# A change to a kernel

A Trainium2 kernel in raw Bass. Each change is traced through the code before it is run; then its result is given, and at the end why.

## The inputs

From the reference program:

~~~python
kernel_name = 'mk_xattn_seq_d2_seqx_r4_8c29da'
~~~

The reference program's inputs, by name, type and shape:

~~~text
x: float32 [2, 512, 320]
ctx_768: float32 [2, 1024, 192]
L0_xattn_w_q: float32 [320, 320]
L0_xattn_w_k: float32 [192, 320]
L0_xattn_w_v: float32 [192, 320]
L0_xattn_w_k_dis: float32 [192, 320]
L0_xattn_w_v_dis: float32 [192, 320]
L0_xattn_w_out: float32 [320, 320]
L0_xattn_b_out: float32 [320]
L1_xattn_Wq: float32 [320, 320]
L1_xattn_Wk: float32 [192, 320]
L1_xattn_Wv: float32 [192, 320]
L1_xattn_Wo: float32 [320, 320]
L1_xattn_bo: float32 [320]
~~~

## The kernel

This version passes the check below. Parts that the changes do not touch are left out, as marked.

~~~python
import concourse.bass as bass
import numpy as np
from concourse import mybir
from contextlib import ExitStack
ALU = mybir.AluOpType
ACT = mybir.ActivationFunctionType
AX = mybir.AxisListType
F32 = mybir.dt.float32
BF16 = mybir.dt.bfloat16
F32R = mybir.dt.float32r
def two_layer_cross_attention(nc, x, ctx_768, w_q0, w_k0, w_v0, w_kd0, w_vd0, w_out0, b_out0,
                              w_q1, w_k1, w_v1, w_o1, b_o1, out):
    B, SQ, DM = x.shape
    SK, DC = ctx_768.shape[1:]
    P = 128
    NT = B * SQ // P
    TB = NT // B
    NKT = SK // P
    H0, D0, NS, TOK = 8, 40, 3, 16
    SETS = (0, SK - TOK, TOK)
    KEY0 = NS * TOK
    COL0 = H0 * KEY0
    H1, D1, GH = 20, 16, 4
    GW = GH * D1
    GB = H1 // GH
    NG = B * GB
    CH = [(0, 128), (128, 128), (256, 64)]
    CC = [(0, 128), (128, 64)]
    HC = [(0, 3), (3, 3), (6, 2)]
    NPAIR = [(0, 0), (0, 1), (0, 2), (1, 0), (1, 1), (2, 0)]
    STK = len(NPAIR) * D1
    PB = 3
    BUF = 3
    LEAD = 12
    UNITS = GH * TB * 2
    MAX_BANK = [[0, 1, 0], [1, 0, 7, 1], [0, 7, 1, 0, 7], [1, 0, 7, 1], [0, 7, 1, 0], [1, 0, 1], [0, 1, 7, 0, 1], [7, 0, 1, 7]]
    PLACE = [sum(len(m) for m in MAX_BANK[:kt]) for kt in range(NKT)]
    KT_LEAD = PLACE.index(UNITS - LEAD)
    BANK_AT = sum(MAX_BANK, [])
    assert len(BANK_AT) == UNITS
    FREED_BY = []
    for at in range(UNITS):
        FREED_BY.append(next(d for d in range(1, UNITS + 1) if BANK_AT[at - d] == BANK_AT[at]))
    TAIL_BANK = (0, 1, 3, 4)
    k_parts = nc.dram_tensor("k_parts", [3, B * DM, SK], BF16, kind="Internal").ap()
    q_parts = nc.dram_tensor("q_parts", [3, B * DM, SQ], BF16, kind="Internal").ap()
    with ExitStack() as ctx:
        def sb(name, shape, dt=F32):
            return ctx.enter_context(nc.sbuf_tensor(name, shape, dt))
        def passing(*tensors):
            with ExitStack() as place:
                return [place.enter_context(nc.sbuf_tensor(name, shape, F32)) for name, shape in tensors]
        def sem(name):
            return ctx.enter_context(nc.semaphore(name))
        ident_f = sb("ident_f", [P, P])
        ident_b = sb("ident_b", [P, P], BF16)
        xs = sb("xs", [P, NT, DM])
        (cs,) = passing(("cs", [P, B * NKT, DC]))
        xTl, wq1l = passing(("xTl", [P, 2, B * SQ]), ("wq1l", [P, 3, DM]))
# ... lines 60 to 83 left out
        U = sb("U", [P, B, 3, DM])
        d0 = sb("d0", [P, 3, COL0])
        max0 = sb("max0", [P, 2, H0 * NS])
        sum0 = sb("sum0", [P, 2, H0 * NS])
        rec0 = sb("rec0", [P, 2, H0 * NS])
        (wo1,) = passing(("wo1", [P, 3, DM]))
        parts = sb("parts", [P, PB, 3, 512], BF16)
        rest = sb("rest", [P, 2, 512])
        x0Tl, wq0h, wq0l = passing(("x0Tl", [P, 2, B * SQ]), ("wq0h", [P, 3, DM]), ("wq0l", [P, 3, DM]))
        _, cTl = passing(("KS_first_buffers", [P, (BUF - 1) * GH * SK // 2]), ("cTl", [P, 1, B * SK]))
        KS = sb("KS", [P, BUF, GH, SK], BF16)
        QS = sb("QS", [P, BUF, GH, SQ], BF16)
        q0T = QS[:, :, :, :].rearrange("p a b c -> p (a b c)").bitcast(F32).rearrange(
            "p (c t) -> p c t", c=3)
        V = sb("V", [P, NG, NKT, GW])
        VS = sb("VS", [P, BUF, NKT, GH, 2 * D1])
        vs = VS[:, :, :, :, :].rearrange("p a k h d -> p (a k h d)")
# ... lines 101 to 107 left out
        pT = pr[:, nk + nv:nk + nv + 2 * COL0].rearrange("p (r n) -> p r n", r=2)
        o_rec = sb("o_rec", [P, TB * GH])
        mx = sb("mx", [P, BUF, UNITS])
        neg = sb("neg", [P, TB * GH])
        neg_r = sb("neg_r", [P, TB * GH])
        one = sb("one", [P, TB * GH])
        neg_p = sb("neg_p", [P, 3, GH, TB], BF16)
        mT = sb("mT", [3 * GH, SQ], BF16)
        ps = ctx.enter_context(nc.psum_tensor("ps", [P, 8, 512], F32))
        x_in = [sem(f"x_in{b}") for b in range(B)]
        c_in = [sem(f"c_in{b}") for b in range(B)]
        wq0_in, wkv0_in, wout0_in = sem("wq0_in"), sem("wkv0_in"), sem("wout0_in")
        wq1_in, wk1_in, wv1_in, wo1_in, bias_in = sem("wq1_in"), sem("wk1_in"), sem("wv1_in"), sem("wo1_in"), sem("bias_in")
        id_step, id_ready, mask_step, mask_ready = sem("id_step"), sem("id_ready"), sem("mask_step"), sem("mask_ready")
        zero_ready, ones_ready = sem("zero_ready"), sem("ones_ready")
# ... lines 123 to 132 left out
        x1T_mm, x1T_copied, x1b_done = sem("x1T_mm"), sem("x1T_copied"), sem("x1b_done")
        cT_low, x1T_low, w_high, w_low = sem("cT_low"), sem("x1T_low"), sem("w_high"), sem("w_low")
        proj_mm, v_copied = sem("proj_mm"), sem("v_copied")
        hi_done, rest_done, mid_done, lo_done = sem("hi_done"), sem("rest_done"), sem("mid_done"), sem("lo_done")
        stored = [sem(f"stored{k}") for k in range(B * 9)]
        stack_in = [sem(f"stack_in{j}") for j in range(BUF)]
        v_staged, max_mm, max_done = sem("v_staged"), sem("max_mm"), sem("max_done")
        neg_made, neg_step, neg_done, mT_mm, turned_read, m_in = sem("neg_made"), sem("neg_step"), sem("neg_done"), sem("mT_mm"), sem("turned_read"), sem("m_in")
        s_mm, exp_done, pv_mm = sem("s_mm"), sem("exp_done"), sem("pv_mm")
        o_copied, oT_mm, o_rec_done, o_norm = sem("o_copied"), sem("oT_mm"), sem("o_rec_done"), sem("o_norm")
        fT_mm, fT_copied, fT_low, fin_mm, fin_added, out_done = sem("fT_mm"), sem("fT_copied"), sem("fT_low"), sem("fin_mm"), sem("fin_added"), sem("out_done")
# ... lines 144 to 146 left out
        STEPS = NT + 4
        k0, k1, v0 = k_units[0], k_units[1], v_units[0]
        plan = [k0[0:1] + v0[0:1], k0[1:2] + v0[1:2], k0[2:3] + v0[2:3], k0[3:4], k0[4:5], k0[5:6],
                [], [], q_units[0], v0[3:4] + k1[0:1], v0[4:5], v0[5:6]]
# ... lines 151 to 158 left out
        AHEAD_BANK = [n % 2 for n in range(done)] + [TAIL_BANK[n % len(TAIL_BANK)] for n in range(len(ahead_units) - done)]
        BANK_BEFORE = [max([m for m in range(n) if AHEAD_BANK[m] == AHEAD_BANK[n]], default=None) for n in range(len(ahead_units))]
        tail = []
# ... lines 162 to 166 left out
        TURN = 2 + next(n for n, (_, units) in enumerate(tail) if (0, UNITS - 1) in units)
        assert TURN < len(tail)
        f_tail = sum(len(step) for step in plan)
        order = [u for step in plan for u in step] + late
        split_no = {u: k for k, u in enumerate(u for u in order if u[0] != "v")}
        PROJ = (5, 6, 7)
        block = ctx.enter_context(nc.Block())
        def group_index(g):
            return g if isinstance(g, int) else g.with_bounds(min_val=0, max_val=NG - 1)
        def xT_bank(u):
            return u if u < 3 else u + 1
        def q0_bank(w):
            return (w + 3 if w < 3 else w + 6) % 4
        split_weights = [(wq0, wq0h, wq0l, 2, wq0_in), (wk1, wk1h, wk1l, 1, wk1_in), (wv1, wv1h, wv1l, 1, wv1_in), (wq1, wq1h, wq1l, 2, wq1_in),
                         (wo1, wo1h, wo1l, 2, wo1_in)]
        def products(w_cols, wh, wl, x_cols, xh, xl):
            whole = wh.shape[1] - 1
            rows = CH[2][1]
            pairs = []
            for k in range(whole):
                pairs += [(wh[:, k, w_cols], xh[:, k, x_cols]), (wh[:, k, w_cols], xl[:, k, x_cols]), (wl[:, k, w_cols], xh[:, k, x_cols])]
            pairs += [(wh[:, whole, w_cols], xh[:, whole, x_cols]), (wl[0:rows, whole, w_cols], xh[0:rows, whole, x_cols])]
            return [(a.bitcast(F32R), b.bitcast(F32R)) for a, b in pairs]
        def outputs_over_sums(g, o):
            dst = attn[:, :, bass.ds(group_index(g), 1), :].rearrange("p q o (h d) -> p q (o h) d", d=D1)
            o = o.rearrange("p (m c) -> p m c", c=2 * D1)[:, :, 0:D1].rearrange("p (q h) d -> p q h d", q=TB)
            return dst, o, o_rec[:, :].rearrange("p (q h) -> p q h", q=TB).unsqueeze(3).to_broadcast([P, TB, GH, D1])
        def load_weight(eng, dst, w, rows, s):
            whole, rest = w.shape[0] // rows, w.shape[0] % rows
            eng.dma_start(dst[0:rows, 0:whole, :], w[0:whole * rows, :].rearrange("(c p) n -> p c n", p=rows)).then_inc(s, 16)
            eng.dma_start(dst[0:rest, whole, :], w[whole * rows:, :]).then_inc(s, 16)
        @block.sync
        def _(sp):
# ... lines 200 to 209 left out
            def store(u):
                k = split_no[u]
                sp.wait_ge(lo_done, k + 1)
                r = k % PB
                if u[0] == "q":
                    r0, n = CH[u[2]]
                    dst = q_parts[:, u[1] * DM + r0:u[1] * DM + r0 + n, :].rearrange("a r n -> r a n")
                    sp.dma_start(dst, parts[0:n, r, :, :]).then_inc(stored[k], 16)
                else:
                    r0, n = CH[u[2]]
                    dst = k_parts[:, u[1] * DM + r0:u[1] * DM + r0 + n, u[3] * 512:u[3] * 512 + 512].rearrange("a r n -> r a n")
                    sp.dma_start(dst, parts[0:n, r, :, :]).then_inc(stored[k], 16)
            def load(g, j, stack, scratch, parts_of):
                for n, a in enumerate(parts_of):
                    v = scratch[a, bass.ds(group_index(g) * GW, GW), :].rearrange("(h d) n -> d h n", d=D1)
                    sp.dma_start(stack[n * D1:n * D1 + D1, j, :, :], v).then_inc(stack_in[j], 16)
            def load_k(g, j):
                load(g, j, KS, k_parts, [pk for _, pk in NPAIR])
            def load_q(g, j):
                load(g, j, QS, q_parts, [pq for pq, _ in NPAIR])
            def scratch_written(units):
                for u in units:
                    sp.wait_ge(stored[split_no[u]], 16)
            for u in k_units[0]:
                store(u)
            scratch_written(k_units[0])
            load_k(0, 0)
            load_k(1, 1)
            store(q_units[0][0])
            store(q_units[0][1])
            scratch_written(q_units[0][0:1])
            sp.wait_ge(s0_mm, NT)
            load_q(0, 0)
            for u in q_units[0][2:]:
# ... lines 244 to 248 left out
            scratch_written(q_units[0][1:] + k_units[1] + q_units[1])
            def max_rows(g, j):
                sp.wait_ge(turned_read, 2 * g if not isinstance(g, int) or g else 1)
                sp.dma_start(QS[STK:STK + 3, j, :, :], mT[:, :]).then_inc(m_in, 16)
            max_rows(0, 0)
            with sp.Fori(0, NG // BUF) as i:
                for j in range(BUF):
                    g = i * BUF + j
                    if j < BUF - 1:
                        sp.wait_ge(s_mm, g * 16 + 1)
                        load_k(g + 2, (j + 2) % BUF)
                        load_q(g + 2, (j + 2) % BUF)
                    else:
                        with sp.If(i < NG // BUF - 1):
                            sp.wait_ge(s_mm, g * 16 + 1)
                            load_k(g + 2, (j + 2) % BUF)
                            load_q(g + 2, (j + 2) % BUF)
# ... lines 266 to 271 left out
        def _(pool):
            def diagonal(m, done):
                pool.affine_select(out=m, in_=m, compare_op=ALU.not_equal, fill=1.0, base=0,
                                   pattern=[[-1, P]], channel_multiplier=1).then_inc(done, 1)
            pool.memset(ident_f[:, :], 0.0).then_inc(id_step, 1)
            pool.memset(ident_b[:, :], 0.0).then_inc(id_step, 1)
            pool.memset(mask_k[:, :], 1.0).then_inc(mask_step, 1)
            pool.wait_ge(id_step, 2)
            diagonal(ident_f[:, :], id_ready)
            diagonal(ident_b[:, :], id_ready)
            mk = mask_k[:, :].rearrange("p (h k) -> p h k", h=3)
            mv = mask_v[:, :].rearrange("p (h k) -> p h k", h=3)
            pool.wait_ge(mask_step, 1)
# ... lines 285 to 289 left out
            pool.wait_ge(mask_step, 3)
            pool.tensor_scalar(mask_v[:, :], mask_k[:, :], 0.5, None, ALU.mult).then_inc(mask_step, 1)
            pool.wait_ge(mask_step, 4)
            pool.tensor_scalar(mv[:, :, TOK:2 * TOK], mk[:, :, TOK:2 * TOK], 1.0, None, ALU.mult).then_inc(mask_ready, 1)
            pool.memset(v0bd, 0.0).then_inc(zero_ready, 1)
            pair_of_ones = float(np.array([0x3F803F80], np.uint32).view(np.float32)[0])
            pool.memset(one[:, :], 1.0).then_inc(ones_ready, 1)
            for b in range(B):
                pool.wait_ge(x_in[b], 16)
                pool.wait_ge(xT_mm, 3 * b + 3)
# ... lines 300 to 302 left out
            pool.wait_ge(w_low, 2 * len(split_weights))
            pool.memset(VS[:, :, :, :, :], 1.0).then_inc(ones_ready, 1)
            pool.wait_ge(q0_mm, 3 * B)
            pool.wait_ge(mask_ready, 1)
            pool.wait_ge(zero_ready, 1)
            pool.wait_ge(xb_done, B)
            pool.wait_ge(ones_ready, 2)
            pool.memset(KS[STK:STK + 3, 0:BUF - 1, :, :].rearrange("p a b c -> p (a b c)").bitcast(F32), pair_of_ones).then_inc(ones_ready, 1)
            pool.wait_ge(ones_ready, 3)
            def split(u):
                if u[0] == "v":
                    return
                k = split_no[u]
                n = CH[u[2]][1]
                pool.wait_ge(mid_done, k + 1)
                pool.tensor_tensor(parts[0:n, k % PB, 2, :], rest[0:n, k % 2, :], parts[0:n, k % PB, 1, :],
                                   ALU.subtract).then_inc(lo_done, 1)
            for s in range(STEPS):
                if 1 <= s <= NT:
                    t = s - 1
                    pool.wait_ge(rec0_done, t + 1)
                    e = d0[:, t % 3, :].rearrange("p (g k) -> p g k", k=TOK)
                    rb = rec0[:, t % 2, :].unsqueeze(2).to_broadcast([P, H0 * NS, TOK])
                    pool.tensor_tensor(e, e, rb, ALU.mult).then_inc(norm0_done, 1)
                for u in plan[s - 1] if s else []:
                    split(u)
                if 4 <= s < NT + 4:
                    t = s - 4
                    pool.wait_ge(x1T_mm, t + 1)
                    pool.tensor_tensor(xs[:, t, :], xs[:, t, :], bias1[:, :], ALU.add).then_inc(x1b_done, 1)
            for u in plan[-1]:
                split(u)
            def stage_v(g, j):
                src = V[:, bass.ds(group_index(g), 1), :, :].rearrange("p o k (h d) -> p (o k) h d", h=GH)
                pool.tensor_copy(VS[:, j, :, :, 0:D1], src).then_inc(v_staged, 1)
            def neg_parts(g):
                pool.wait_ge(neg_made, g + 1)
                pool.wait_ge(mT_mm, g)
                pv = [neg_p[:, a, :, :].rearrange("p h q -> p (h q)") for a in range(3)]
                pool.tensor_tensor(pv[0], neg[:, :], one[:, :], ALU.mult).then_inc(neg_step, 1)
                pool.wait_ge(neg_step, g * 3 + 1)
                pool.tensor_tensor(neg_r[:, :], neg[:, :], pv[0], ALU.subtract).then_inc(neg_step, 1)
                pool.wait_ge(neg_step, g * 3 + 2)
                pool.tensor_tensor(pv[1], neg_r[:, :], one[:, :], ALU.mult).then_inc(neg_step, 1)
                pool.wait_ge(neg_step, g * 3 + 3)
                pool.tensor_tensor(pv[2], neg_r[:, :], pv[1], ALU.subtract).then_inc(neg_done, 1)
            def divide(g):
                pool.wait_ge(o_rec_done, g + 1)
                pool.tensor_tensor(*outputs_over_sums(g, o_turned[:, :]), ALU.mult).then_inc(o_norm, 1)
            pool.wait_ge(ones_ready, 3)
            for u, _ in tail:
                split(u)
            neg_parts(0)
            pool.wait_ge(v_copied, B * NKT)
            stage_v(0, 0)
            pool.wait_ge(v_staged, 1)
            pool.memset(KS[STK:STK + 3, BUF - 1, :, :].rearrange("p b c -> p (b c)").bitcast(F32), pair_of_ones).then_inc(ones_ready, 1)
            pool.wait_ge(ones_ready, 4)
            with pool.Fori(0, NG // BUF) as i:
                for j in range(BUF):
                    g = i * BUF + j
# ... lines 364 to 373 left out
        def _(act):
# ... lines 375 to 378 left out
            def copy_q0(b, c0, c1):
                for c in range(c0, c1):
                    w = 3 * b + c
                    n = HC[c][1] * D0
                    act.wait_ge(q0_mm, w + 1)
                    act.copy(q0T[0:n, c, b * SQ:(b + 1) * SQ], ps[0:n, q0_bank(w), :]).then_inc(q0_copied, 1)
            def copy_context(v):
                qd, c = v // 2, v % 2
                n = CC[c][1]
                act.wait_ge(cT_mm, v + 1)
                act.copy(cT[0:n, c, qd * 512:qd * 512 + 512].bitcast(F32R), ps[0:n, 4 + v % 4, :]).then_inc(cT_copied, 1)
            def weight_high(w, high, low, whole, w_in):
                n = CH[2][1]
                act.wait_ge(w_in, 32)
                act.copy(high[:, 0:whole, :].bitcast(F32R), w[:, 0:whole, :]).then_inc(w_high, 1)
                act.copy(high[0:n, whole, :].bitcast(F32R), w[0:n, whole, :]).then_inc(w_high, 1)
                act.copy(high[n:2 * n, whole, :].bitcast(F32R), w[0:n, whole, :]).then_inc(w_high, 1)
            def x_transposed(b):
                for c, (_, n) in enumerate(CH):
                    act.wait_ge(xT_mm, 3 * b + c + 1)
                    act.copy(x0T[0:n, c, b * SQ:(b + 1) * SQ].bitcast(F32R), ps[0:n, xT_bank(3 * b + c), :]).then_inc(x_high, 1)
# ... lines 400 to 415 left out
            for y in range(3 * B):
                b, k = y // 3, y % 3
                act.wait_ge(u_mm, y + 1)
                act.copy(U[:, b, k, :], ps[:, 6 + y % 2, 0:DM]).then_inc(u_copied, 1)
            behind = []
            def second_part():
                while behind:
                    k, n = behind.pop(0)
                    act.wait_ge(rest_done, k + 1)
                    act.copy(parts[0:n, k % PB, 1, :], rest[0:n, k % 2, :]).then_inc(mid_done, 1)
            def take(u, f):
                if len(behind) == 2 or f >= f_tail:
                    second_part()
                act.wait_ge(proj_mm, f + 1)
                if u[0] == "v":
                    g0 = u[1] * GB
                    act.copy(V[:, g0:g0 + GB, u[2], :], ps[:, PROJ[f % 3], 0:DM].rearrange("p (g n) -> p g n", g=GB)).then_inc(v_copied, 1)
                    return
                k = split_no[u]
                n = CH[u[2]][1]
                if k >= PB:
                    act.wait_ge(stored[k - PB], 16)
                act.copy(parts[0:n, k % PB, 0, :], ps[0:n, PROJ[f % 3], :]).then_inc(hi_done, 1)
                behind.append((k, n))
            def mT_copy(g, bank=7):
                act.wait_ge(mT_mm, g + 1)
                if not isinstance(g, int):
                    act.wait_ge(m_in, g * 16)
                act.copy(mT[:, :], ps[:, bank, :].bitcast(BF16)[0:3 * GH, 0:SQ]).then_inc(turned_read, 1)
            f = 0
            for s in range(STEPS):
                if s < NT:
                    act.wait_ge(sub0_done, s + 1)
                    act.activation(d0[:, s % 3, :], d0[:, s % 3, :], ACT.Exp, scale=float(D0) ** -0.5).then_inc(exp0_done, 1)
                second_part()
                if 2 <= s < NT + 2:
                    t = s - 2
                    act.wait_ge(pT_mm, t + 1)
# ... lines 454 to 469 left out
            def exp_pair(g, kt, p):
                n = g * 16 + (2 * kt + p)
                act.wait_ge(s_mm, n + 1)
                if kt >= 2:
                    act.wait_ge(pv_mm, g * NKT + (kt - 1))
                act.activation(probs[:, (2 * kt + p) % 4, :, :], ps[:, 2 + 2 * p:4 + 2 * p, :], ACT.Exp,
                               scale=float(D1) ** -0.5).then_inc(exp_done, 1)
            def copy_o(g):
                act.wait_ge(pv_mm, g * NKT + NKT)
                act.copy(o_raw[:, :], ps[:, 6, :]).then_inc(o_copied, 1)
            def copy_turned(g):
                act.wait_ge(oT_mm, g + 1)
                act.copy(o_turned[:, :], ps[:, 7, :]).then_inc(turned_read, 1)
            def copy_final(t):
                act.wait_ge(fT_mm, t + 1)
                if t >= 2:
                    act.wait_ge(fin_mm, t - 1)
                bk = 0 if t < TB else 2 + t % 2
                act.copy(oT[:, t % 2, 0:2, :].bitcast(F32R), ps[:, bk, 0:2 * P].rearrange("p (c n) -> p c n", c=2)).then_inc(fT_copied, 1)
                act.copy(oT[0:64, t % 2, 2, :].bitcast(F32R), ps[0:64, bk, 2 * P:3 * P]).then_inc(fT_copied, 1)
# ... lines 490 to 527 left out
        def _(dve):
            def x_transposed(b):
                for c, (_, n) in enumerate(CH):
                    cols = slice(b * SQ, (b + 1) * SQ)
                    low = x0Tl[:, c, cols] if c < 2 else x0T[n:2 * n, 2, cols]
                    dve.wait_ge(x_high, 3 * b + c + 1)
                    dve.tensor_tensor(low.bitcast(F32R), ps[0:n, xT_bank(3 * b + c), :], x0T[0:n, c, cols], ALU.subtract).then_inc(x_low, 1)
            def weight_low(m):
                w, high, low, whole, _ = split_weights[m]
                n = CH[2][1]
                dve.wait_ge(w_high, 3 * m + 3)
                dve.tensor_tensor(low[:, 0:whole, :].bitcast(F32R), w[:, 0:whole, :], high[:, 0:whole, :], ALU.subtract).then_inc(w_low, 1)
                dve.tensor_tensor(low[0:n, whole, :].bitcast(F32R), w[0:n, whole, :], high[0:n, whole, :], ALU.subtract).then_inc(w_low, 1)
# ... lines 541 to 569 left out
            def leave_rest(u, f):
                if u[0] == "v":
                    return
                k = split_no[u]
                n = CH[u[2]][1]
                dve.wait_ge(hi_done, k + 1)
                if k >= 2:
                    dve.wait_ge(lo_done, k - 1)
                dve.tensor_tensor(rest[0:n, k % 2, :], ps[0:n, PROJ[f % 3], :], parts[0:n, k % PB, 0, :],
                                  ALU.subtract).then_inc(rest_done, 1)
            def maximum(g, j, u, bank):
                n = g * UNITS + u
                dve.wait_ge(max_mm, n + 1)
                dve.tensor_reduce(mx[:, j, u:u + 1], ps[:, bank, :], AX.X, ALU.max).then_inc(max_done, 1)
            def negate(g, j):
                dve.wait_ge(max_done, g * UNITS + UNITS)
                dve.wait_ge(neg_done, g)
                dve.tensor_reduce(neg[:, :], mx[:, j, :].rearrange("p (m h) -> p m h", h=2), AX.X, ALU.max,
                                  negate=True).then_inc(neg_made, 1)
            f = 0
            for s in range(STEPS):
# ... lines 591 to 630 left out
            def invert_sums(g, o, read):
                dve.wait_ge(*read)
                dve.reciprocal(o_rec[:, :], o.rearrange("p (m c) -> p m c", c=2 * D1)[:, :, D1]).then_inc(o_rec_done, 1)
# ... lines 634 to 644 left out
                    def maxima():
                        for n, bank in enumerate(MAX_BANK[kt]):
                            maximum(g + ahead - j, ahead % BUF, (PLACE[kt] + n + LEAD) % UNITS, bank)
# ... lines 648 to 664 left out
            def final_low(t):
                bank = ps[:, 0 if t < TB else 2 + t % 2, :]
                dve.wait_ge(fT_copied, 2 * t + 2)
                dve.tensor_tensor(oTl[:, t % 2, :, :].bitcast(F32R), bank[:, 0:2 * P].rearrange("p (c n) -> p c n", c=2),
                                  oT[:, t % 2, 0:2, :], ALU.subtract).then_inc(fT_low, 1)
                dve.tensor_tensor(oT[64:P, t % 2, 2, :].bitcast(F32R), bank[0:64, 2 * P:3 * P], oT[0:64, t % 2, 2, :],
                                  ALU.subtract).then_inc(fT_low, 1)
            def final(t):
                dve.wait_ge(fin_mm, t + 1)
                dve.wait_ge(x1b_done, t + 1)
                bk = 1 if t < TB else 4 + t % 2
                dve.tensor_tensor(xs[:, t, :], ps[:, bk, 0:DM], xs[:, t, :], ALU.add).then_inc(fin_added, 1)
# ... lines 677 to 691 left out
        def _(pe):
            def mm_chain(dst, pairs, s=None):
                for n, (l, r) in enumerate(pairs):
                    m = pe.matmul(dst, l, r, start=(n == 0), stop=(n == len(pairs) - 1))
                if s is not None:
                    m.then_inc(s, 1)
                return m
            pe.wait_ge(id_ready, 1)
            def turn_x(b):
                pe.wait_ge(x_in[b], 16)
                for c, (r0, n) in enumerate(CH):
                    u = 3 * b + c
                    for k in range(TB):
                        m = pe.transpose(ps[0:n, xT_bank(u), k * P:(k + 1) * P], xs[:, b * TB + k, r0:r0 + n], ident_f[:, :])
                    m.then_inc(xT_mm, 1)
            def queries0(b, c0, c1):
                pe.wait_ge(w_low, 2)
                pe.wait_ge(x_low, 3 * b + 3)
                if b:
                    pe.wait_ge(q0_copied, 3)
                for c in range(c0, c1):
                    h0, nh = HC[c]
                    mm_chain(ps[0:nh * D0, q0_bank(3 * b + c), :],
                             products(slice(h0 * D0, (h0 + nh) * D0), wq0h, wq0l, slice(b * SQ, (b + 1) * SQ), x0T, x0Tl), q0_mm)
# ... lines 716 to 719 left out
            def turn_context(v):
                qd, c = v // 2, v % 2
                r0, n = CC[c]
                pe.wait_ge(c_in[qd // 2], 16)
                if v >= 4:
                    pe.wait_ge(cT_low, v - 3)
                for k in range(4):
                    m = pe.transpose(ps[0:n, 4 + v % 4, k * P:(k + 1) * P], cs[:, qd * 4 + k, r0:r0 + n], ident_f[:, :])
                m.then_inc(cT_mm, 1)
# ... lines 729 to 754 left out
            def evacuated(u):
                if u[0] == "v":
                    pe.wait_ge(v_copied, u[1] * NKT + u[2] + 1)
                else:
                    pe.wait_ge(rest_done, split_no[u] + 1)
            def project(u, f):
                bank = PROJ[f % 3]
                pe.wait_ge(w_low, 2 * len(split_weights))
                pe.wait_ge(cT_low, 8)
                if f >= 3:
                    evacuated(order[f - 3])
                if u[0] == "k":
                    _, b, c, h = u
                    r0, n = CH[c]
                    keys = slice(b * SK + h * 512, b * SK + h * 512 + 512)
                    mm_chain(ps[0:n, bank, :], products(slice(r0, r0 + n), wk1h, wk1l, keys, cT, cTl), proj_mm)
                elif u[0] == "v":
                    _, b, t = u
                    pairs = products(slice(0, DM), wv1h, wv1l, slice(b * SK + t * P, b * SK + (t + 1) * P), cT, cTl)
                    mm_chain(ps[:, bank, 0:DM], [(x_part, w_part) for w_part, x_part in pairs], proj_mm)
                else:
                    _, b, c = u
                    r0, n = CH[c]
                    pe.wait_ge(x1T_low, 2 * TB * (b + 1))
                    mm_chain(ps[0:n, bank, :], products(slice(r0, r0 + n), wq1h, wq1l, slice(b * SQ, (b + 1) * SQ), xT, xTl), proj_mm)
            def max_scores(j, u, bank):
                h, qt, half = u // (2 * TB), u // 2 % TB, u % 2
                pe.matmul(ps[:, bank, :], QS[0:STK, j, h, qt * P:(qt + 1) * P], KS[0:STK, j, h, half * 512:half * 512 + 512],
                          start=True, stop=True).then_inc(max_mm, 1)
            per_load = 16 * 2 * len(NPAIR)
            def max_ahead(units):
                for g, m in units:
                    k = g * UNITS + m
                    if k == 0:
                        pe.wait_ge(sub0_done, NT)
                    if m == 0:
                        pe.wait_ge(stack_in[g], per_load)
                    if k == AHEAD_BANK.index(3):
                        pe.wait_ge(x1_added, NT)
                    if k == AHEAD_BANK.index(4):
                        pe.wait_ge(x1T_low, 2 * NT)
                    if BANK_BEFORE[k] is not None:
                        pe.wait_ge(max_done, BANK_BEFORE[k] + 1)
                    max_scores(g, m, AHEAD_BANK[k])
# ... lines 799 to 836 left out
            def neg_rows(g, bank=7):
                pe.wait_ge(neg_done, g + 1)
                for qt in range(TB):
                    m = pe.transpose(ps[:, bank, :].bitcast(BF16)[0:3 * GH, qt * P:(qt + 1) * P], neg_p[:, :, :, qt], ident_b[:, :])
                m.then_inc(mT_mm, 1)
            def scores(g, j, kt, p):
                n = g * 16 + (2 * kt + p)
                if not isinstance(n, int) or n >= 2:
                    pe.wait_ge(exp_done, n - 1)
                for h in (2 * p, 2 * p + 1):
                    m = pe.matmul(ps[:, 2 + h, :], KS[0:STK + 3, j, h, kt * P:(kt + 1) * P], QS[0:STK + 3, j, h, :],
                                  start=True, stop=True)
                m.then_inc(s_mm, 1)
            def values(g, j, kt):
                pe.wait_ge(exp_done, g * 16 + (2 * kt + 2))
                for h in range(GH):
                    m = pe.matmul(ps[2 * D1 * h:2 * D1 * (h + 1), 6, :], VS[:, j, kt, h, :],
                                  probs[:, (2 * kt + h // 2) % 4, h % 2, :], start=(kt == 0), stop=(kt == NKT - 1))
                m.then_inc(pv_mm, 1)
            def turn_o(g):
                pe.wait_ge(o_copied, g)
                if isinstance(g, int) and g == NG:
                    pe.wait_ge(turned_read, 2 * g - 1)
                elif isinstance(g, int):
                    pe.wait_ge(turned_read, 2 * g)
                else:
                    pe.wait_ge(turned_read, 2 * g)
                    pe.wait_ge(max_done, g * UNITS + UNITS + LEAD)
                for qt in range(TB):
                    m = pe.transpose(ps[:, 7, qt * P:(qt + 1) * P], o_raw[:, qt * P:(qt + 1) * P], ident_f[:, :])
                m.then_inc(oT_mm, 1)
            def final_turn(t):
                b, qt = t // TB, t % TB
                if t < TB:
                    pe.wait_ge(o_norm, GB)
                    if t == 0:
                        pe.wait_ge(max_done, NG * UNITS)
                    else:
                        pe.wait_ge(fT_low, 2 * t)
                else:
                    pe.wait_ge(o_norm, NG)
                    pe.wait_ge(fT_low, 2 * (t - 1))
                bk = 0 if t < TB else 2 + t % 2
                for c in range(2):
                    pe.transpose(ps[:, bk, c * P:(c + 1) * P], attn[:, qt, b * GB + 2 * c:b * GB + 2 * c + 2, :].rearrange("p g n -> p (g n)"), ident_f[:, :])
                pe.transpose(ps[0:64, bk, 2 * P:3 * P], attn[:, qt, b * GB + 4, :], ident_f[:, :]).then_inc(fT_mm, 1)
            def final_mm(t):
                pe.wait_ge(fT_low, 2 * t + 2)
                if t < TB:
                    if t >= 1:
                        pe.wait_ge(fin_added, t)
                else:
                    pe.wait_ge(fin_added, t - 1)
                bk = 1 if t < TB else 4 + t % 2
                mm_chain(ps[:, bk, 0:DM], [(x_part, w_part) for w_part, x_part in
                                                products(slice(0, DM), wo1h, wo1l, slice(0, P), oT[:, t % 2, :, :], oTl[:, t % 2, :, :])], fin_mm)
            def group(g, j, i, last):
                for kt in range(NKT):
# ... lines 895 to 909 left out
                    def maxima_if(n0, n1):
                        if last or n0 == n1 or kt < KT_LEAD or j < BUF - 1:
                            maxima(n0, n1)
                        else:
                            with pe.If(i < NG // BUF - 1):
                                maxima(n0, n1)
                    maxima_if(0, 2)
                    if kt < NKT - 1:
                        scores(g, j, kt + 1, 0)
                    elif not last:
                        pe.wait_ge(m_in, g * 16 + 32)
                        if j == 1:
                            pe.wait_ge(ones_ready, 4)
                        scores(g + 1, (j + 1) % BUF, 0, 0)
                    count = len(MAX_BANK[kt])
                    late_from = min(3, count - 1)
# ... lines 926 to 943 left out
                            final_turn(kt // 2)
                        else:
                            final_mm(kt // 2)
            pe.wait_ge(id_ready, 2)
            for n, (u, units) in enumerate(tail):
                project(u, f)
                f += 1
                max_ahead(units)
                if n == TURN:
                    neg_rows(0, 2)
            for u in order[-3:]:
                evacuated(u)
            pe.wait_ge(ones_ready, 3)
            pe.wait_ge(max_done, len(ahead_units))
            pe.wait_ge(m_in, 16)
            scores(0, 0, 0, 0)
            scores(0, 0, 0, 1)
            with pe.Fori(0, NG // BUF) as i:
# ... lines 962 to 970 left out
_INS = ['x', 'ctx_768', 'L0_xattn_w_q', 'L0_xattn_w_k', 'L0_xattn_w_v', 'L0_xattn_w_k_dis', 'L0_xattn_w_v_dis',
        'L0_xattn_w_out', 'L0_xattn_b_out', 'L1_xattn_Wq', 'L1_xattn_Wk', 'L1_xattn_Wv', 'L1_xattn_Wo', 'L1_xattn_bo']
_OUTS = [((2, 512, 320), 'float32')]
def kernel(**inputs):
# ... lines 975 to 980 left out
    for name in _INS:
        a = _np.ascontiguousarray(inputs[name])
        arrays[f"in_{name}_dram"] = a
        args.append(nc.dram_tensor(f"in_{name}_dram", a.shape, _mybir.dt.from_np(a.dtype), kind="ExternalInput").ap())
    for i, (shape, dtype) in enumerate(_OUTS):
        dt = _mybir.dt.from_np(_np.dtype(dtype))
        args.append(nc.dram_tensor(f"out_{i}_dram", shape, dt, kind="ExternalOutput").ap())
# ... lines 988 to 992 left out
~~~

## The check

Each version is built for the chip and then run in the instruction-level simulator with its race detector on. The run must end, and the outputs must be finite and agree with the reference within bounds. A version can fail by a data race, a semaphore race, a deadlock, NaN or inf, wrong values, a read of memory that it has not written, or a refusal by the build. The simulator fills memory that was never written with NaN and refuses most reads of bytes that still belong to an earlier tile.

## Change 1, to the kernel above

~~~diff
--- before.py
+++ after.py
@@ -27,8 +27,11 @@
     CH = [(0, 128), (128, 128), (256, 64)]
     CC = [(0, 128), (128, 64)]
     HC = [(0, 3), (3, 3), (6, 2)]
-    NPAIR = [(0, 0), (0, 1), (0, 2), (1, 0), (1, 1), (2, 0)]
+    NPAIR = [(0, 0), (0, 1), (1, 0)]
     STK = len(NPAIR) * D1
+    HALF = P // 2
+    PAIRS = GH // 2
+    SIDES = [(0, slice(0, STK)), (HALF, slice(HALF, HALF + STK))]
     PB = 3
     BUF = 3
     LEAD = 12
@@ -42,8 +45,8 @@
     for at in range(UNITS):
         FREED_BY.append(next(d for d in range(1, UNITS + 1) if BANK_AT[at - d] == BANK_AT[at]))
     TAIL_BANK = (0, 1, 3, 4)
-    k_parts = nc.dram_tensor("k_parts", [3, B * DM, SK], BF16, kind="Internal").ap()
-    q_parts = nc.dram_tensor("q_parts", [3, B * DM, SQ], BF16, kind="Internal").ap()
+    k_parts = nc.dram_tensor("k_parts", [2, B * DM, SK], F32, kind="Internal").ap()
+    q_parts = nc.dram_tensor("q_parts", [2, B * DM, SQ], F32, kind="Internal").ap()
     with ExitStack() as ctx:
         def sb(name, shape, dt=F32):
             return ctx.enter_context(nc.sbuf_tensor(name, shape, dt))
@@ -53,7 +56,6 @@
         def sem(name):
             return ctx.enter_context(nc.semaphore(name))
         ident_f = sb("ident_f", [P, P])
-        ident_b = sb("ident_b", [P, P], BF16)
         xs = sb("xs", [P, NT, DM])
         (cs,) = passing(("cs", [P, B * NKT, DC]))
         xTl, wq1l = passing(("xTl", [P, 2, B * SQ]), ("wq1l", [P, 3, DM]))
@@ -87,14 +89,12 @@
         sum0 = sb("sum0", [P, 2, H0 * NS])
         rec0 = sb("rec0", [P, 2, H0 * NS])
         (wo1,) = passing(("wo1", [P, 3, DM]))
-        parts = sb("parts", [P, PB, 3, 512], BF16)
-        rest = sb("rest", [P, 2, 512])
+        parts = sb("parts", [P, PB, 2, 512])
         x0Tl, wq0h, wq0l = passing(("x0Tl", [P, 2, B * SQ]), ("wq0h", [P, 3, DM]), ("wq0l", [P, 3, DM]))
-        _, cTl = passing(("KS_first_buffers", [P, (BUF - 1) * GH * SK // 2]), ("cTl", [P, 1, B * SK]))
-        KS = sb("KS", [P, BUF, GH, SK], BF16)
-        QS = sb("QS", [P, BUF, GH, SQ], BF16)
-        q0T = QS[:, :, :, :].rearrange("p a b c -> p (a b c)").bitcast(F32).rearrange(
-            "p (c t) -> p c t", c=3)
+        _, cTl = passing(("KS_first_buffers", [P, (BUF - 1) * PAIRS * SK]), ("cTl", [P, 1, B * SK]))
+        KS = sb("KS", [P, BUF, PAIRS, SK], F32R)
+        (q0T,) = passing(("q0T", [P, 3, B * SQ]))
+        QS = sb("QS", [P, BUF, PAIRS, SQ], F32R)
         V = sb("V", [P, NG, NKT, GW])
         VS = sb("VS", [P, BUF, NKT, GH, 2 * D1])
         vs = VS[:, :, :, :, :].rearrange("p a k h d -> p (a k h d)")
@@ -108,11 +108,9 @@
         pT = pr[:, nk + nv:nk + nv + 2 * COL0].rearrange("p (r n) -> p r n", r=2)
         o_rec = sb("o_rec", [P, TB * GH])
         mx = sb("mx", [P, BUF, UNITS])
-        neg = sb("neg", [P, TB * GH])
-        neg_r = sb("neg_r", [P, TB * GH])
-        one = sb("one", [P, TB * GH])
-        neg_p = sb("neg_p", [P, 3, GH, TB], BF16)
-        mT = sb("mT", [3 * GH, SQ], BF16)
+        neg = sb("neg", [P, PAIRS, TB, 2])
+        neg_p = sb("neg_p", [P, 2, 2, PAIRS, TB])
+        mT = sb("mT", [2 * GH, SQ])
         ps = ctx.enter_context(nc.psum_tensor("ps", [P, 8, 512], F32))
         x_in = [sem(f"x_in{b}") for b in range(B)]
         c_in = [sem(f"c_in{b}") for b in range(B)]
@@ -133,11 +131,11 @@
         x1T_mm, x1T_copied, x1b_done = sem("x1T_mm"), sem("x1T_copied"), sem("x1b_done")
         cT_low, x1T_low, w_high, w_low = sem("cT_low"), sem("x1T_low"), sem("w_high"), sem("w_low")
         proj_mm, v_copied = sem("proj_mm"), sem("v_copied")
-        hi_done, rest_done, mid_done, lo_done = sem("hi_done"), sem("rest_done"), sem("mid_done"), sem("lo_done")
+        hi_done, lo_done = sem("hi_done"), sem("lo_done")
         stored = [sem(f"stored{k}") for k in range(B * 9)]
         stack_in = [sem(f"stack_in{j}") for j in range(BUF)]
         v_staged, max_mm, max_done = sem("v_staged"), sem("max_mm"), sem("max_done")
-        neg_made, neg_step, neg_done, mT_mm, turned_read, m_in = sem("neg_made"), sem("neg_step"), sem("neg_done"), sem("mT_mm"), sem("turned_read"), sem("m_in")
+        neg_made, neg_done, mT_mm, turned_read, m_in = sem("neg_made"), sem("neg_done"), sem("mT_mm"), sem("turned_read"), sem("m_in")
         s_mm, exp_done, pv_mm = sem("s_mm"), sem("exp_done"), sem("pv_mm")
         o_copied, oT_mm, o_rec_done, o_norm = sem("o_copied"), sem("oT_mm"), sem("o_rec_done"), sem("o_norm")
         fT_mm, fT_copied, fT_low, fin_mm, fin_added, out_done = sem("fT_mm"), sem("fT_copied"), sem("fT_low"), sem("fin_mm"), sem("fin_added"), sem("out_done")
@@ -221,8 +219,9 @@
                     sp.dma_start(dst, parts[0:n, r, :, :]).then_inc(stored[k], 16)
             def load(g, j, stack, scratch, parts_of):
                 for n, a in enumerate(parts_of):
-                    v = scratch[a, bass.ds(group_index(g) * GW, GW), :].rearrange("(h d) n -> d h n", d=D1)
-                    sp.dma_start(stack[n * D1:n * D1 + D1, j, :, :], v).then_inc(stack_in[j], 16)
+                    for side, (r0, _) in enumerate(SIDES):
+                        v = scratch[a, bass.ds(group_index(g) * GW, GW), :].rearrange("(p s d) n -> s d p n", s=2, d=D1)[side]
+                        sp.dma_start(stack[r0 + n * D1:r0 + n * D1 + D1, j, :, :].bitcast(F32), v).then_inc(stack_in[j], 16)
             def load_k(g, j):
                 load(g, j, KS, k_parts, [pk for _, pk in NPAIR])
             def load_q(g, j):
@@ -233,6 +232,7 @@
             for u in k_units[0]:
                 store(u)
             scratch_written(k_units[0])
+            sp.wait_ge(ones_ready, 3)
             load_k(0, 0)
             load_k(1, 1)
             store(q_units[0][0])
@@ -249,13 +249,16 @@
             scratch_written(q_units[0][1:] + k_units[1] + q_units[1])
             def max_rows(g, j):
                 sp.wait_ge(turned_read, 2 * g if not isinstance(g, int) or g else 1)
-                sp.dma_start(QS[STK:STK + 3, j, :, :], mT[:, :]).then_inc(m_in, 16)
+                for side, (r0, _) in enumerate(SIDES):
+                    sp.dma_start(QS[r0 + STK:r0 + STK + 2, j, :, :].bitcast(F32), mT[side * GH:(side + 1) * GH, :]).then_inc(m_in, 16)
             max_rows(0, 0)
             with sp.Fori(0, NG // BUF) as i:
                 for j in range(BUF):
                     g = i * BUF + j
                     if j < BUF - 1:
                         sp.wait_ge(s_mm, g * 16 + 1)
+                        if j == 0:
+                            sp.wait_ge(ones_ready, 5)
                         load_k(g + 2, (j + 2) % BUF)
                         load_q(g + 2, (j + 2) % BUF)
                     else:
@@ -274,11 +277,9 @@
                 pool.affine_select(out=m, in_=m, compare_op=ALU.not_equal, fill=1.0, base=0,
                                    pattern=[[-1, P]], channel_multiplier=1).then_inc(done, 1)
             pool.memset(ident_f[:, :], 0.0).then_inc(id_step, 1)
-            pool.memset(ident_b[:, :], 0.0).then_inc(id_step, 1)
             pool.memset(mask_k[:, :], 1.0).then_inc(mask_step, 1)
-            pool.wait_ge(id_step, 2)
+            pool.wait_ge(id_step, 1)
             diagonal(ident_f[:, :], id_ready)
-            diagonal(ident_b[:, :], id_ready)
             mk = mask_k[:, :].rearrange("p (h k) -> p h k", h=3)
             mv = mask_v[:, :].rearrange("p (h k) -> p h k", h=3)
             pool.wait_ge(mask_step, 1)
@@ -292,8 +293,6 @@
             pool.wait_ge(mask_step, 4)
             pool.tensor_scalar(mv[:, :, TOK:2 * TOK], mk[:, :, TOK:2 * TOK], 1.0, None, ALU.mult).then_inc(mask_ready, 1)
             pool.memset(v0bd, 0.0).then_inc(zero_ready, 1)
-            pair_of_ones = float(np.array([0x3F803F80], np.uint32).view(np.float32)[0])
-            pool.memset(one[:, :], 1.0).then_inc(ones_ready, 1)
             for b in range(B):
                 pool.wait_ge(x_in[b], 16)
                 pool.wait_ge(xT_mm, 3 * b + 3)
@@ -306,17 +305,13 @@
             pool.wait_ge(mask_ready, 1)
             pool.wait_ge(zero_ready, 1)
             pool.wait_ge(xb_done, B)
-            pool.wait_ge(ones_ready, 2)
-            pool.memset(KS[STK:STK + 3, 0:BUF - 1, :, :].rearrange("p a b c -> p (a b c)").bitcast(F32), pair_of_ones).then_inc(ones_ready, 1)
+            pool.wait_ge(ones_ready, 1)
+            def rows_of_ones(j0, j1):
+                for r0, _ in SIDES:
+                    rows = KS[r0 + HALF // 2:r0 + HALF, j0:j1, :, :].bitcast(F32)
+                    pool.memset(rows.rearrange("p a b c -> p (a b c)"), 1.0).then_inc(ones_ready, 1)
+            rows_of_ones(0, BUF - 1)
             pool.wait_ge(ones_ready, 3)
-            def split(u):
-                if u[0] == "v":
-                    return
-                k = split_no[u]
-                n = CH[u[2]][1]
-                pool.wait_ge(mid_done, k + 1)
-                pool.tensor_tensor(parts[0:n, k % PB, 2, :], rest[0:n, k % 2, :], parts[0:n, k % PB, 1, :],
-                                   ALU.subtract).then_inc(lo_done, 1)
             for s in range(STEPS):
                 if 1 <= s <= NT:
                     t = s - 1
@@ -324,40 +319,26 @@
                     e = d0[:, t % 3, :].rearrange("p (g k) -> p g k", k=TOK)
                     rb = rec0[:, t % 2, :].unsqueeze(2).to_broadcast([P, H0 * NS, TOK])
                     pool.tensor_tensor(e, e, rb, ALU.mult).then_inc(norm0_done, 1)
-                for u in plan[s - 1] if s else []:
-                    split(u)
                 if 4 <= s < NT + 4:
                     t = s - 4
                     pool.wait_ge(x1T_mm, t + 1)
                     pool.tensor_tensor(xs[:, t, :], xs[:, t, :], bias1[:, :], ALU.add).then_inc(x1b_done, 1)
-            for u in plan[-1]:
-                split(u)
             def stage_v(g, j):
                 src = V[:, bass.ds(group_index(g), 1), :, :].rearrange("p o k (h d) -> p (o k) h d", h=GH)
                 pool.tensor_copy(VS[:, j, :, :, 0:D1], src).then_inc(v_staged, 1)
             def neg_parts(g):
-                pool.wait_ge(neg_made, g + 1)
-                pool.wait_ge(mT_mm, g)
-                pv = [neg_p[:, a, :, :].rearrange("p h q -> p (h q)") for a in range(3)]
-                pool.tensor_tensor(pv[0], neg[:, :], one[:, :], ALU.mult).then_inc(neg_step, 1)
-                pool.wait_ge(neg_step, g * 3 + 1)
-                pool.tensor_tensor(neg_r[:, :], neg[:, :], pv[0], ALU.subtract).then_inc(neg_step, 1)
-                pool.wait_ge(neg_step, g * 3 + 2)
-                pool.tensor_tensor(pv[1], neg_r[:, :], one[:, :], ALU.mult).then_inc(neg_step, 1)
-                pool.wait_ge(neg_step, g * 3 + 3)
-                pool.tensor_tensor(pv[2], neg_r[:, :], pv[1], ALU.subtract).then_inc(neg_done, 1)
+                pool.wait_ge(neg_made, 2 * g + 2)
+                high, low = (neg_p[:, :, a, :, :].rearrange("x s p q -> x p q s") for a in range(2))
+                pool.tensor_tensor(low, neg[:, :, :, :], high, ALU.subtract).then_inc(neg_done, 1)
             def divide(g):
                 pool.wait_ge(o_rec_done, g + 1)
                 pool.tensor_tensor(*outputs_over_sums(g, o_turned[:, :]), ALU.mult).then_inc(o_norm, 1)
-            pool.wait_ge(ones_ready, 3)
-            for u, _ in tail:
-                split(u)
             neg_parts(0)
             pool.wait_ge(v_copied, B * NKT)
             stage_v(0, 0)
             pool.wait_ge(v_staged, 1)
-            pool.memset(KS[STK:STK + 3, BUF - 1, :, :].rearrange("p b c -> p (b c)").bitcast(F32), pair_of_ones).then_inc(ones_ready, 1)
-            pool.wait_ge(ones_ready, 4)
+            rows_of_ones(BUF - 1, BUF)
+            pool.wait_ge(ones_ready, 5)
             with pool.Fori(0, NG // BUF) as i:
                 for j in range(BUF):
                     g = i * BUF + j
@@ -417,15 +398,7 @@
                 b, k = y // 3, y % 3
                 act.wait_ge(u_mm, y + 1)
                 act.copy(U[:, b, k, :], ps[:, 6 + y % 2, 0:DM]).then_inc(u_copied, 1)
-            behind = []
-            def second_part():
-                while behind:
-                    k, n = behind.pop(0)
-                    act.wait_ge(rest_done, k + 1)
-                    act.copy(parts[0:n, k % PB, 1, :], rest[0:n, k % 2, :]).then_inc(mid_done, 1)
             def take(u, f):
-                if len(behind) == 2 or f >= f_tail:
-                    second_part()
                 act.wait_ge(proj_mm, f + 1)
                 if u[0] == "v":
                     g0 = u[1] * GB
@@ -435,19 +408,17 @@
                 n = CH[u[2]][1]
                 if k >= PB:
                     act.wait_ge(stored[k - PB], 16)
-                act.copy(parts[0:n, k % PB, 0, :], ps[0:n, PROJ[f % 3], :]).then_inc(hi_done, 1)
-                behind.append((k, n))
+                act.copy(parts[0:n, k % PB, 0, :].bitcast(F32R), ps[0:n, PROJ[f % 3], :]).then_inc(hi_done, 1)
             def mT_copy(g, bank=7):
                 act.wait_ge(mT_mm, g + 1)
                 if not isinstance(g, int):
-                    act.wait_ge(m_in, g * 16)
-                act.copy(mT[:, :], ps[:, bank, :].bitcast(BF16)[0:3 * GH, 0:SQ]).then_inc(turned_read, 1)
+                    act.wait_ge(m_in, g * 32)
+                act.copy(mT[:, :], ps[0:2 * GH, bank, :]).then_inc(turned_read, 1)
             f = 0
             for s in range(STEPS):
                 if s < NT:
                     act.wait_ge(sub0_done, s + 1)
                     act.activation(d0[:, s % 3, :], d0[:, s % 3, :], ACT.Exp, scale=float(D0) ** -0.5).then_inc(exp0_done, 1)
-                second_part()
                 if 2 <= s < NT + 2:
                     t = s - 2
                     act.wait_ge(pT_mm, t + 1)
@@ -573,10 +544,8 @@
                 k = split_no[u]
                 n = CH[u[2]][1]
                 dve.wait_ge(hi_done, k + 1)
-                if k >= 2:
-                    dve.wait_ge(lo_done, k - 1)
-                dve.tensor_tensor(rest[0:n, k % 2, :], ps[0:n, PROJ[f % 3], :], parts[0:n, k % PB, 0, :],
-                                  ALU.subtract).then_inc(rest_done, 1)
+                dve.tensor_tensor(parts[0:n, k % PB, 1, :].bitcast(F32R), ps[0:n, PROJ[f % 3], :], parts[0:n, k % PB, 0, :],
+                                  ALU.subtract).then_inc(lo_done, 1)
             def maximum(g, j, u, bank):
                 n = g * UNITS + u
                 dve.wait_ge(max_mm, n + 1)
@@ -584,7 +553,10 @@
             def negate(g, j):
                 dve.wait_ge(max_done, g * UNITS + UNITS)
                 dve.wait_ge(neg_done, g)
-                dve.tensor_reduce(neg[:, :], mx[:, j, :].rearrange("p (m h) -> p m h", h=2), AX.X, ALU.max,
+                halves = mx[:, j, :].rearrange("x (p q h s) -> x p q s h", p=PAIRS, q=TB, h=2)
+                dve.tensor_reduce(neg[:, :, :, :], halves, AX.X, ALU.max, negate=True).then_inc(neg_made, 1)
+                dve.wait_ge(mT_mm, g)
+                dve.tensor_reduce(neg_p[:, :, 0, :, :].bitcast(F32R).rearrange("x s p q -> x p q s"), halves, AX.X, ALU.max,
                                   negate=True).then_inc(neg_made, 1)
             f = 0
             for s in range(STEPS):
@@ -756,7 +728,7 @@
                 if u[0] == "v":
                     pe.wait_ge(v_copied, u[1] * NKT + u[2] + 1)
                 else:
-                    pe.wait_ge(rest_done, split_no[u] + 1)
+                    pe.wait_ge(lo_done, split_no[u] + 1)
             def project(u, f):
                 bank = PROJ[f % 3]
                 pe.wait_ge(w_low, 2 * len(split_weights))
@@ -778,10 +750,11 @@
                     pe.wait_ge(x1T_low, 2 * TB * (b + 1))
                     mm_chain(ps[0:n, bank, :], products(slice(r0, r0 + n), wq1h, wq1l, slice(b * SQ, (b + 1) * SQ), xT, xTl), proj_mm)
             def max_scores(j, u, bank):
-                h, qt, half = u // (2 * TB), u // 2 % TB, u % 2
-                pe.matmul(ps[:, bank, :], QS[0:STK, j, h, qt * P:(qt + 1) * P], KS[0:STK, j, h, half * 512:half * 512 + 512],
+                pair, qt, half, side = u // (4 * TB), u // 4 % TB, u // 2 % 2, u % 2
+                rows = SIDES[side][1]
+                pe.matmul(ps[:, bank, :], QS[rows, j, pair, qt * P:(qt + 1) * P], KS[rows, j, pair, half * 512:half * 512 + 512],
                           start=True, stop=True).then_inc(max_mm, 1)
-            per_load = 16 * 2 * len(NPAIR)
+            per_load = 16 * 2 * 2 * len(NPAIR)
             def max_ahead(units):
                 for g, m in units:
                     k = g * UNITS + m
@@ -837,14 +810,15 @@
             def neg_rows(g, bank=7):
                 pe.wait_ge(neg_done, g + 1)
                 for qt in range(TB):
-                    m = pe.transpose(ps[:, bank, :].bitcast(BF16)[0:3 * GH, qt * P:(qt + 1) * P], neg_p[:, :, :, qt], ident_b[:, :])
+                    m = pe.transpose(ps[0:2 * GH, bank, qt * P:(qt + 1) * P], neg_p[:, :, :, :, qt].rearrange("x s a p -> x (s a p)"), ident_f[:, :])
                 m.then_inc(mT_mm, 1)
             def scores(g, j, kt, p):
                 n = g * 16 + (2 * kt + p)
                 if not isinstance(n, int) or n >= 2:
                     pe.wait_ge(exp_done, n - 1)
-                for h in (2 * p, 2 * p + 1):
-                    m = pe.matmul(ps[:, 2 + h, :], KS[0:STK + 3, j, h, kt * P:(kt + 1) * P], QS[0:STK + 3, j, h, :],
+                for side, (r0, _) in enumerate(SIDES):
+                    rows = slice(r0, r0 + STK + 2)
+                    m = pe.matmul(ps[:, 2 + 2 * p + side, :], KS[rows, j, p, kt * P:(kt + 1) * P], QS[rows, j, p, :],
                                   start=True, stop=True)
                 m.then_inc(s_mm, 1)
             def values(g, j, kt):
@@ -917,9 +891,7 @@
                     if kt < NKT - 1:
                         scores(g, j, kt + 1, 0)
                     elif not last:
-                        pe.wait_ge(m_in, g * 16 + 32)
-                        if j == 1:
-                            pe.wait_ge(ones_ready, 4)
+                        pe.wait_ge(m_in, g * 32 + 64)
                         scores(g + 1, (j + 1) % BUF, 0, 0)
                     count = len(MAX_BANK[kt])
                     late_from = min(3, count - 1)
@@ -944,7 +916,6 @@
                             final_turn(kt // 2)
                         else:
                             final_mm(kt // 2)
-            pe.wait_ge(id_ready, 2)
             for n, (u, units) in enumerate(tail):
                 project(u, f)
                 f += 1
@@ -953,9 +924,8 @@
                     neg_rows(0, 2)
             for u in order[-3:]:
                 evacuated(u)
-            pe.wait_ge(ones_ready, 3)
             pe.wait_ge(max_done, len(ahead_units))
-            pe.wait_ge(m_in, 16)
+            pe.wait_ge(m_in, 32)
             scores(0, 0, 0, 0)
             scores(0, 0, 0, 1)
             with pe.Fori(0, NG // BUF) as i:
~~~

### Trace

1. Hunks in order.
- `NPAIR` goes from 6 to 3 pairs, so `STK` is 48; `HALF`=64, `PAIRS`=2 and `SIDES` at partitions 0 and 64 are new.
- `k_parts` and `q_parts` become two F32 parts.
- `ident_b`, `rest`, `one` and `neg_r` go.
- `parts` becomes `[P,3,2,512]` F32.
- `KS` and `QS` become F32R `[P,3,2,...]`, and `q0T` becomes a `passing` tensor.
- `neg`, `neg_p` and `mT` get new shapes.
- `rest_done`, `mid_done` and `neg_step` go.
- SP: loads split by side, waits on `ones_ready` 3 and 5, two DMAs in `max_rows`.
- Pool: `split` removed, `rows_of_ones` added, shorter `neg_parts`.
- ACT: `second_part` removed, `mT_copy` counts by 32.
- DVE: writes the low part and raises `lo_done`; `negate` reduces twice.
- PE: new `max_scores`, `neg_rows`, `scores`, `m_in` counts; `ones_ready` and `id_ready` waits dropped.

2. Space and aliases. `KS` was 3·4·1024·2 = 24576 bytes and is 3·2·1024·4 = 24576. `KS_first_buffers` is 2·2·1024·4 = 16384, so `cTl` (8192) still lies exactly on buffer 2. `x0Tl`+`wq0h`+`wq0l` = 8192+3840+3840 = 15872, inside buffers 0 and 1. `q0T` is 3·1024·4 = 12288, and `QS` is 3·2·512·4 = 12288, the same place. `parts` is 12288 against 13312 with `rest`. `wo1` (3840) lies in slot 0; ACT first writes it after `proj_mm`, and `project` waits `w_low, 2 * len(split_weights)`, so `wo1` has been read. Growth of `mT` (+1024) is offset by `parts` (-1024) and `ident_b` (-256).

3. Split pipeline. ACT writes `parts[...,0,:]` rounded, `hi_done`; DVE waits `hi_done, k + 1`, writes part 1, `lo_done`. SP's `store` waits `lo_done, k + 1`, which implies both parts. Slot reuse, k=3: ACT waits `stored[0]` before the high write, and DVE follows ACT. PSUM bank reuse: `evacuated` waits `lo_done`, the last reader of `PROJ[f % 3]`. The store shapes are `[n,2,512]` on both sides.

4. Loads. `"(p s d) n -> s d p n"` indexed by side gives `[16,2,n]`, head h = 2p+s. Destination starts are 0,16,32 and 64,80,96, ending at 47 and 111. Parts: K gets 0,1,0 and Q gets 0,0,1, hence high·high, low·high, high·low. DMAs per buffer: 3·2 for K and 3·2 for Q, 12·16 = 192 = 16·2·2·3 = `per_load`. The F32 bitcast on the F32R destination means no cast on an SP DMA; the Trainium skill's DMA page makes a float32r destination a cast, reserved to GpSimd.

5. Ones rows. The memsets cover partitions 32..63 and 96..127, which overlap load rows 32..47 and 96..111. Does a late memset wipe loaded data? `ones_ready` now counts VS = 1, buffers 0 and 1 = 2 and 3, buffer 2 = 4 and 5. SP waits 3 before `load_k(0, 0)` and 5 before the g=2 load at j=0. Both orders close. PE lost its own waits but reads after `stack_in[j]`, raised by loads that follow those waits, so rows 48..49 and 112..113 are ordered too.

6. Can SP's wait at 3 stall? Pool reaches those memsets before its `STEPS` loop, needing `w_low`, `q0_mm`, `mask_ready`, `zero_ready` and `xb_done`. None of these printed waits needs a store or load issued after SP's wait. No cycle shows.

7. Buffer 2 memset over `cTl`. The removed tail `split(u)` calls also made Pool wait for every K projection, and K projections read `cTl`. What remains is `neg_parts(0)` and `v_copied, B * NKT`. ACT takes units in PE order, so 16 V copies cover every K unit ahead of the last V unit. If a K unit follows the last V unit, the memset would race with its matmul. The lines building `late` and `tail` are left out, so this order cannot be shown; it stays an open risk, not a finding. Buffers 0 and 1 are closed by `q0_mm, 3 * B`.

8. Maxima. u = pair·16 + qt·4 + half·2 + side, 32 units. `"x (p q h s) -> x p q s h"` reduces over half, matching. Adjacent units use different row tiles; the skill's PSUM page warns that different row tiles must not write one bank at once. `MAX_BANK` runs 0,1,0,1,0,7,1,0,7,...: neighbours differ, and reuse goes through `max_done`. `scores` puts the sides on 2+2p and 3+2p, also different banks, and head 2p+side is what `exp_pair` and `values` expect.

9. Negated maxima. DVE for g=0: waits `max_done` 32, writes `neg` (`neg_made` 1), then high in `neg_p` (2); Pool waits 2 and writes low, `neg_done` 1. For g=4: DVE waits `neg_done` 4 before `neg`, `mT_mm` 4 before `neg_p`, and Pool waits 10. Pool's low write follows DVE's `mT_mm` wait through `neg_made`, so the dropped wait is covered. `neg_rows(g-1)` does not need `negate(g)`, so DVE's new wait makes no printed cycle. Operands have at most three free dimensions for `tensor_tensor`; the reduce input has four, p and q mergeable.

10. Transpose. Strides of `neg_p[..., qt]`: s 16, a 8, p 4, one run of 8 at step 4, legal. Output is fp32 in `ps[0:8, bank]`, one whole bank. Row = 4s+2a+p; `mT[side*4:side*4+4]` flattens as (a,p), matching `QS[2 rows, 2 pairs, 512]`.

11. Is `low` unrounded for the F32R matmul? It is the residue of a rounded high part, already short; a tiny common shift cancels in the softmax because the sum column uses the same probabilities.

12. `m_in`: 32 per group. `mT_copy(g)` needs g·32, PE before group g+1 needs (g+2)·32 = `g * 32 + 64`, and the start needs 32. All are full totals, so no partial count can satisfy them. `id_step` 1 and `id_ready` 1 match the single identity.

13. F32R operands at partitions 64..113 start at a permitted row tile, and the memsets start at 32 and 96. The Trainium skill does not say that a DMA- or memset-filled F32R operand is refused.

14. Weighing: counts, shapes and aliases agree throughout the printed lines. The riskiest new access is the widened ones memset overlapping load rows, closed by `sp.wait_ge(ones_ready, 3)` and `sp.wait_ge(ones_ready, 5)`. What remains is the hidden unit order of step 7 (a race if K comes last) and builder rules on F32R. The forecast is a pass.

Verdict before the run: it passes the check (chance of passing: 73 in 100).

### Result

The version passed the check. It also gave the right result on a Trainium2 chip.

## Why change 1 passed

A near version read memory that it had not written, or went out of bounds:

~~~text
RuntimeError: Attempt to read data for sbuf tensor q0T (id: 52) accessed memory that's potentially conflicting with
  - V (line 52, 
~~~

From that version to this one:

~~~diff
--- before.py
+++ after.py
@@ -94,6 +94,6 @@
         _, cTl = passing(("KS_first_buffers", [P, (BUF - 1) * PAIRS * SK]), ("cTl", [P, 1, B * SK]))
         KS = sb("KS", [P, BUF, PAIRS, SK], F32R)
+        (q0T,) = passing(("q0T", [P, 3, B * SQ]))
         QS = sb("QS", [P, BUF, PAIRS, SQ], F32R)
-        (q0T,) = passing(("q0T", [P, 3, B * SQ]))
         V = sb("V", [P, NG, NKT, GW])
         VS = sb("VS", [P, BUF, NKT, GH, 2 * D1])
@@ -233,5 +233,5 @@
                 store(u)
             scratch_written(k_units[0])
-            sp.wait_ge(ones_ready, 4)
+            sp.wait_ge(ones_ready, 3)
             load_k(0, 0)
             load_k(1, 1)
@@ -259,5 +259,5 @@
                         sp.wait_ge(s_mm, g * 16 + 1)
                         if j == 0:
-                            sp.wait_ge(ones_ready, 6)
+                            sp.wait_ge(ones_ready, 5)
                         load_k(g + 2, (j + 2) % BUF)
                         load_q(g + 2, (j + 2) % BUF)
~~~

The easiest place to break is `q0T`. `passing` reserves an address and frees it at once, so the next tensor lands on it. In this version `(q0T,) = passing(...)` stands before `QS`. Both take 12288 bytes per partition, so `q0T` overlays `QS` exactly. `QS` is first written by `load_q(0, 0)`, after `sp.wait_ge(s0_mm, NT)`, so the layer-0 score matmuls, the likely last readers of `q0T`, are done. The old kernel had the same overlay through a view of `QS`.

In the near version `q0T` stood after `QS`, so it covered the first 12288 bytes of `V`. ACT fills `V` in `take` from the first plan step, with no wait on those readers. The message names a `q0T` read conflicting with `V`. The rule is from the code and the message.

The near version also had `ones_ready` waits of 4 and 6. The increments total 5: `VS` one, buffers 0 and 1 two, buffer 2 two. Only 3 arrive before `neg_parts(0)`, which needs maxima of loaded data, so SP waiting for 4 would likely deadlock (not run). The values 3 and 5 match the `rows_of_ones` increments.

The trace in hindsight. The forecast was right. Step 5 decided the `ones_ready` part: counts 1, 3 and 5 recount correctly. Step 2 placed `q0T` on `QS` with the right 12288 bytes, but never named what orders its readers before the `QS` loads, `sp.wait_ge(s0_mm, NT)`, so the main risk was closed only by position. Step 8 checked `MAX_BANK` but not `AHEAD_BANK`; there `BANK_BEFORE` and `max_done` order bank reuse. Step 7 rested on left-out unit order; the pass settles that doubt for the simulator, and the chip's right result supports it. Step 13's doubt about F32R operands filled by DMA or memset is settled by the build. Step 11's small residue was argued, and the passing values agree.

To carry over. When a tensor is placed by a reserve-and-free helper, work out which later tensor takes its bytes and find the wait between its last read and that tensor's first write. When memsets on a shared semaphore are removed or split, recount every wait against the increments reachable by then.
